# A change to a kernel

A Trainium2 kernel in raw Bass. Each change is traced through the code before it is run; then its result is given, and at the end why.

## The inputs

From the reference program:

~~~python
kernel_name = 'mk_vit_tower_d1_tok_img768_r4_ab8a28'
~~~

The reference program's inputs, by name, type and shape:

~~~text
x: float32 [64, 3, 128, 128]
L0_tok_patch_w: float32 [192, 3, 16, 16]
L0_tok_patch_b: float32 [192]
L0_tok_ln_g: float32 [192]
L0_tok_ln_b: float32 [192]
L0_tok_qkv_w: float32 [192, 576]
L0_tok_qkv_b: float32 [576]
L0_tok_proj_w: float32 [192, 192]
L0_tok_proj_b: float32 [192]
L0_tok_ff1_w: float32 [192, 768]
L0_tok_ff1_b: float32 [768]
L0_tok_ff2_w: float32 [768, 192]
L0_tok_ff2_b: float32 [192]
L0_attn_in_proj_weight: float32 [576, 192]
L0_attn_in_proj_bias: float32 [576]
L0_attn_logit_scale: float32 [12, 1, 1]
L0_attn_head_scale: float32 [12, 1, 1]
L0_attn_out_w: float32 [192, 192]
L0_attn_out_b: float32 [192]
L0_ffn_wq: float32 [192, 192]
L0_ffn_bq: float32 [192]
L0_ffn_wk: float32 [192, 192]
L0_ffn_bk: float32 [192]
L0_ffn_wv: float32 [192, 192]
L0_ffn_bv: float32 [192]
L0_ffn_wo: float32 [192, 192]
L0_ffn_bo: float32 [192]
L0_ffn_ln1_g: float32 [192]
L0_ffn_ln1_b: float32 [192]
L0_ffn_ln2_g: float32 [192]
L0_ffn_ln2_b: float32 [192]
L0_ffn_fc1_w: float32 [768, 192]
L0_ffn_fc1_b: float32 [768]
L0_ffn_fc2_w: float32 [192, 768]
L0_ffn_fc2_b: float32 [192]
L0_ffn_r_ln_g: float32 [192]
L0_ffn_r_ln_b: float32 [192]
L0_ffn_r_in_w: float32 [128, 192]
L0_ffn_r_in_b: float32 [128]
L0_ffn_r_o1_w: float32 [128, 256]
L0_ffn_r_o1_b: float32 [128]
L0_ffn_r_o2_w: float32 [64, 128]
L0_ffn_r_o2_b: float32 [64]
L0_ffn_r_o3_w: float32 [4, 64]
L0_ffn_r_o3_b: float32 [4]
L0_ffn_lra_down: float32 [3, 64, 192]
L0_ffn_lra_up: float32 [3, 192, 64]
~~~

## The kernel

This version passes the check below. Parts that the changes do not touch are left out, as marked.

~~~python
from contextlib import ExitStack
import numpy as np
import concourse.bass as bass
from concourse import mybir
F32 = mybir.dt.float32
F32R = mybir.dt.float32r
I32 = mybir.dt.int32
ALU = mybir.AluOpType
ACT = mybir.ActivationFunctionType
AX = mybir.AxisListType.X
IMAGES, SEQ, DIM, HEADS, MLP = 64, 64, 192, 12, 768
PATCH, CHANNELS = 16, 3
FEATS = CHANNELS * PATCH * PATCH
P = 128
# ... lines 15 to 18 left out
GROUP = 512
TILES = GROUP // P
GROUPS = TOKENS // GROUP
KP = FEATS // P
KM = MLP // P
PART = 256
PARTS = TOKENS // PART
UNITS = 2 * TOKENS // P
UPP = 2 * PART // P
UPG = 8
RHD, RH2, BITS = 128, 64, 2
RANK3 = 192
ROW = DIM + 8
EPS = 1e-5
LOGIT_SCALE_MAX = float(np.log(100.0))
NORM_MIN2 = 1e-24
HIGH_BITS = -(1 << 12)
RSQRT_BITS = 0x5F3759DF
def sweep(engine, turns, lags, body):
    for i in range(lags + 1):
        body(i, lambda lag, i=i: 0 <= i - lag < turns)
    with engine.Fori(lags + 1, turns) as i:
        body(i, lambda lag: True)
    for i in range(turns, turns + lags):
        body(i, lambda lag, i=i: 0 <= i - lag < turns)
def sweep_pairs(engine, turns, lags, body):
    for i in range(2):
        body(i, i, lambda lag, i=i: 0 <= i - lag < turns)
    with engine.Fori(1, turns // 2) as pair:
        for a in range(2):
            body(2 * pair + a, a, lambda lag: True)
    for i in range(turns, turns + lags):
        body(i, i % 2, lambda lag, i=i: 0 <= i - lag < turns)
def wait(engine, sem, value):
    if isinstance(value, int) and value <= 0:
        return
    engine.wait_ge(sem, value)
def waits(engine, *pairs):
    values = [v for _, v in pairs]
    for v in values:
        if not isinstance(v, int):
            engine.compute_val(v)
    for (sem, _), value in zip(pairs, values):
        wait(engine, sem, value)
class Memory:
    def __init__(self, nc, ctx, phase):
        self.nc, self.ctx, self.phase, self.held = nc, ctx, phase, []
        ctx.callback(self.clear)
    def clear(self):
        self.nc.clear_and_free_semaphores(self.held)
        self.nc.all_engine_barrier()
    def sb(self, name, shape, dtype=F32):
        return self.ctx.enter_context(self.nc.sbuf_tensor(f"{self.phase}_{name}", shape, dtype))
    def ps(self, name, shape=(P, 512)):
        return self.ctx.enter_context(self.nc.psum_tensor(f"{self.phase}_{name}", list(shape), F32))
    def sem(self, name):
        self.held.append(self.nc.alloc_semaphore(f"{self.phase}_{name}"))
        return self.held[-1]
# ... lines 77 to 83 stand in the diff
        plan[which].append((dst, src))
        counts[which] += 16
    def chunked(which, name, key, rows, chunks, cols, bias=None):
        w[name] = mem.sb(name, [rows + (bias is not None), chunks, cols])
        take(which, w[name][0:rows, :, :], ins[key].rearrange("(c p) n -> p c n", p=rows))
        if bias:
            take(which, w[name][rows:rows + 1, chunks - 1, :], ins[bias].rearrange("(a n) -> a n", a=1))
    def column(which, name, key, rows, chunks):
        w[name] = mem.sb(name, [rows, chunks])
        take(which, w[name][:, :], ins[key + "_col"])
    def spread(which, name, key, cols):
        w[name] = mem.sb(name, [P, cols])
        take(which, w[name][:, :], ins[key].rearrange("(a n) -> a n", a=1).to_broadcast([P, cols]))
# ... lines 97 to 103 stand in the diff
    plain("patch", "pe", "pe", P, DIM)
    plain("patch", "ident", "ident", P, P)
    chunked("ff", "ff1", "tok_ff1_w", HALF, 2, MLP, "tok_ff1_b")
    chunked("ff", "ff2", "tok_ff2_w", P, KM, DIM)
    column("ff", "ff2_col", "tok_ff2_b", HALF, 2)
    spread("ff", "ff2_b", "tok_ff2_b", DIM)
    chunked("tok", "tok_qkv", "tok_qkv_w", HALF, 2, 3 * DIM, "tok_qkv_b")
    chunked("tok", "tok_proj", "tok_proj_w", HALF, 2, DIM, "tok_proj_b")
    chunked("cos", "cos_qkv", "cos_qkv_w", HALF, 2, 3 * DIM, "cos_qkv_b")
    chunked("cos", "cos_proj", "cos_proj_w", HALF, 2, DIM, "attn_out_b")
    spread("cos", "logit_scale", "logit_scale", HEADS)
    column("cos", "head_scale", "head_scale", HALF, 2)
    plain("ffn", "first_token", "first_token", P, 1)
    chunked("ffn", "r_in_raw", "r_in_w", HALF, 2, RHD)
    chunked("ffn", "ffn_qkv_raw", "ffn_qkv_w", HALF, 2, 3 * DIM)
    chunked("ffn", "fc1_raw", "fc1_w", HALF, 2, MLP)
    chunked("ffn", "ffn_proj", "ffn_proj_w", HALF, 2, DIM, "ffn_bo")
    chunked("ffn", "fc2", "fc2_w", P, KM, DIM)
    spread("ffn", "fc2_b", "ffn_fc2_b", DIM)
    chunked("ffn", "r_o1", "r_o1_w", RHD, 2, RHD)
    column("ffn", "r_o1_b", "ffn_r_o1_b", RHD, 1)
    plain("ffn", "r_o2", "r_o2_w", RHD, RH2)
    column("ffn", "r_o2_b", "ffn_r_o2_b", RH2, 1)
    w["r_o3"] = mem.sb("r_o3", [RH2 + 1, 2 * BITS])
    take("ffn", w["r_o3"][0:RH2, :], ins["r_o3_w"])
    take("ffn", w["r_o3"][RH2:RH2 + 1, :], ins["ffn_r_o3_b"].rearrange("(a n) -> a n", a=1))
    chunked("ffn", "lra_down", "lra_down", HALF, 2, RANK3)
    chunked("ffn", "lra_up", "lra_up", HALF, 2, DIM)
    for name in ("r_ln_g", "r_ln_b", "ln1_g", "ln1_b", "ln2_g", "ln2_b"):
        column("ffn", name, "ffn_" + name, HALF, 2)
    w["fold_bias"] = mem.sb("fold_bias", [1, RHD + 3 * DIM + MLP])
    for at, key, n in ((0, "ffn_r_in_b", RHD), (RHD, "ffn_qkv_b", 3 * DIM), (RHD + 3 * DIM, "ffn_fc1_b", MLP)):
        take("ffn", w["fold_bias"][0:1, at:at + n], ins[key].rearrange("(a n) -> a n", a=1))
    w["done"], w["counts"], w["plan"] = done, counts, plan
def start_loads(engine, w, which):
    for dst, src in w["plan"][which]:
        engine.dma_start(dst, src).then_inc(w["done"][which], 16)
def layer(pe, out, lhs, rhs):
    for n, (a, b) in enumerate(zip(lhs, rhs)):
        last = pe.matmul(out, a, b, start=(n == 0), stop=(n == len(lhs) - 1))
    return last
def split_layer(pe, out, lhs, rhs):
    pairs = [(a[m], b[n]) for a, b in zip(lhs, rhs) for m, n in ((0, 0), (0, 1), (1, 0))]
    for n, (a, b) in enumerate(pairs):
        last = pe.matmul(out, a, b, start=(n == 0), stop=(n == len(pairs) - 1))
    return last
def split(dve, x, masked, high, low, steps, n):
    dve.tensor_scalar(masked.bitcast(I32), x.bitcast(I32), HIGH_BITS, None, ALU.bitwise_and).then_inc(steps, 1)
    wait(dve, steps, n + 1)
    dve.tensor_copy(high, masked).then_inc(steps, 1)
    return dve.tensor_tensor(low, x, masked, ALU.subtract)
def split_weights(dve, w, name, steps):
    for c in range(2):
        last = split(dve, *(w[x][0:HALF + c, c, :] for x in (name, "masked", f"{name}_high", f"{name}_low")), steps, 2 * c)
    return last
def split_chunk(high, low, k):
    return [(high[0:HALF + c, c, span(k, P)], low[0:HALF + c, c, span(k, P)]) for c in range(2)]
def split_halves(x):
    return [(x[0:HALF + c, 0, c, :], x[0:HALF + c, 1, c, :]) for c in range(2)]
def halves(x, cols):
    return [x[0:HALF, 0, cols], x[0:HALF + 1, 1, cols]]
def span(n, size):
    return slice(n * size, (n + 1) * size)
def patch_phase(nc, w, patches, x1_dram, y_dram):
    with ExitStack() as ctx:
        mem = Memory(nc, ctx, "patch")
        raw = mem.sb("raw", [P, 2, KP, GROUP])
        xr = mem.sb("xr", [P, TILES, DIM])
        stats = mem.sb("stats", [P, TILES, 6])
        mv = mem.sb("mv", [P, TILES, 2])
        vare = mem.sb("vare", [P, TILES])
        power = mem.sb("power", [P, TILES])
        rstd = mem.sb("rstd", [P, TILES])
        posb = mem.sb("posb", [P, DIM])
        xn = mem.sb("xn", [P, TILES, DIM])
        xg = mem.sb("xg", [P, TILES, DIM])
        x1 = mem.sb("x1", [P, TILES, DIM])
        xm = mem.sb("xm", [HALF, GROUP])
        xT = mem.sb("xT", [HALF + 1, 2, 2, GROUP], F32R)
        hT = mem.sb("hT", [P, KM, GROUP])
        y = mem.sb("y", [P, TILES, DIM])
        yT = mem.sb("yT", [HALF, 2, GROUP])
        ps_patch = [mem.ps(f"ps_patch{i}") for i in range(2)]
        ps_t = [mem.ps(f"ps_t{i}") for i in range(2)]
        ps_h = [mem.ps(f"ps_h{i}") for i in range(2)]
        ps_y = [mem.ps(f"ps_y{i}") for i in range(2)]
        raw_loaded = mem.sems("raw_loaded", 2)
        const_set = mem.sem("const_set")
        posb_set = mem.sem("posb_set")
        patched = mem.sem("patched")
        evacuated = mem.sem("evacuated")
        counted = mem.sem("counted")
        measured = mem.sem("measured")
        varied = mem.sem("varied")
        rooted = mem.sem("rooted")
        normed = mem.sem("normed")
        gained = mem.sem("gained")
        placed = mem.sem("placed")
        turned = mem.sem("turned")
        weight_step = mem.sem("weight_step")
        weight_split = mem.sem("weight_split")
        xt_step = mem.sem("xt_step")
        xt_ready = mem.sem("xt_ready")
        hidden = mem.sem("hidden")
        gelued = mem.sem("gelued")
        y_summed = mem.sem("y_summed")
        y_copied = mem.sem("y_copied")
        y_turned = mem.sem("y_turned")
        y_ready = mem.sem("y_ready")
        x1_stored = mem.sem("x1_stored")
        y_stored = mem.sem("y_stored")
# ... lines 215 to 222 stand in the diff
                        wait(sp, patched, TILES * (i - 1))
                        sp.dma_start(raw[:, par, :, :], patches[i]).then_inc(raw_loaded[par], 16)
                    if isinstance(i, int) and i == 1:
                        for which in ("tok", "cos", "ffn"):
                            start_loads(sp, w, which)
                    if active(1):
                        wait(sp, placed, TILES * i)
                        sp.dma_start(x1_dram[i - 1], x1[:, :, :]).then_inc(x1_stored, 16)
                sweep_pairs(sp, GROUPS, 1, turn)
                sp.wait_ge(x1_stored, 16 * GROUPS)
# ... lines 233 to 242 stand in the diff
                            for t in range(TILES):
# ... lines 244 to 255 stand in the diff
                        wait(pe, xt_ready, 2 * i)
                        for k in range(KM):
                            if k < 2:
                                wait(pe, y_ready, 2 * (i - 1))
                            else:
                                wait(pe, gelued, KM * (i - 1) + k - 1)
# ... lines 262 to 271 stand in the diff
                                last = pe.transpose(ps_h[c][0:HALF, span(t, P)], y[:, t, span(c, HALF)], w["ident"][:, :])
                        last.then_inc(y_turned, 1)
                sweep_pairs(pe, GROUPS, 1, turn)
            @block.scalar
            def _(act):
                act.wait_ge(w["done"]["ff"], w["counts"]["ff"])
                def turn(i, par, active):
                    if active(1):
                        for k in range(KM):
                            wait(act, hidden, KM * (i - 1) + k + 1)
                            act.activation(hT[:, k, :], ps_h[k % 2][:, :], ACT.Gelu_apprx_tanh).then_inc(gelued, 1)
                        for t in range(TILES):
                            wait(act, y_summed, TILES * (i - 1) + t + 1)
                            wait(act, y_turned, i - 1)
                            act.activation(y[:, t, :], ps_y[t % 2][:, 0:DIM], ACT.Copy).then_inc(y_copied, 1)
                        for c in range(2):
                            wait(act, y_turned, i)
                            wait(act, y_stored, 32 * (i - 1))
                            act.activation(yT[:, c, :], ps_h[c][0:HALF, :], ACT.Identity,
                                           bias=w["ff2_col"][:, c:c + 1]).then_inc(y_ready, 1)
                        wait(act, y_ready, 2 * i)
                        for a in range(2):
                            act.dma_start(y_dram[2 * (i - 1) + a], yT[:, :, span(a, PART)]).then_inc(y_stored, 16)
                sweep_pairs(act, GROUPS, 1, turn)
            @block.gpsimd
            def _(pool):
                pool.memset(power[:, :], -0.5).then_inc(const_set, 1)
                pool.wait_ge(w["done"]["patch"], w["counts"]["patch"])
                pool.tensor_tensor(posb[:, :], w["ln_b"][:, :], w["pe"][:, :], ALU.add).then_inc(posb_set, 1)
                pool.wait_ge(const_set, 2)
                pool.wait_ge(posb_set, 1)
                def turn(i, par, active):
                    if active(0):
                        wait(pool, varied, i + 1)
                        pool.tensor_tensor(rstd[:, :], vare[:, :], power[:, :], ALU.pow).then_inc(rooted, 1)
                        for t in range(TILES):
                            wait(pool, normed, TILES * i + t + 1)
                            pool.tensor_tensor(xg[:, t, :], xn[:, t, :], w["ln_g"][:, :], ALU.mult).then_inc(gained, 1)
                        wait(pool, x1_stored, 16 * i)
                        wait(pool, turned, 2 * i)
                        for t in range(TILES):
                            wait(pool, gained, TILES * i + t + 1)
                            pool.tensor_tensor(x1[:, t, :], xg[:, t, :], posb[:, :], ALU.add).then_inc(placed, 1)
                sweep_pairs(pool, GROUPS, 1, turn)
            @block.vector
            def _(dve):
# ... lines 318 to 324 stand in the diff
                            wait(dve, hidden, KM * (i - 1))
                            wait(dve, xt_ready, 2 * (i - 1) + c)
# ... lines 327 to 339 stand in the diff
                        wait(dve, gained, TILES * i)
                        for t in range(TILES):
                            dve.tensor_scalar(xn[:, t, :], xr[:, t, :], mv[:, t, 0:1], rstd[:, t:t + 1],
                                              ALU.subtract, ALU.mult).then_inc(normed, 1)
                    if isinstance(i, int) and i == 0:
                        dve.wait_ge(w["done"]["ff"], w["counts"]["ff"])
                        split_weights(dve, w, "ff1", weight_step).then_inc(weight_split, 1)
                sweep_pairs(dve, GROUPS, 1, turn)
def attention_phase(nc, w, kind, x_src, res_dram, out_dram, big):
    cos = kind == "cos"
    qkv_w = w[{"tok": "tok_qkv", "cos": "cos_qkv", "ffn": "ffn_qkv"}[kind]]
    proj_w = w[{"tok": "tok_proj", "cos": "cos_proj", "ffn": "ffn_proj"}[kind]]
    loaded = w["done"][kind], w["counts"][kind]
    L_S, L_V, L_VCOPY = (9, 6, 8) if cos else (4, 5, 5)
    L_SUM, L_T, L_PV = L_S + 1, L_S + 3, L_S + 4
    L_PROJ = L_PV + 1
    L_N = 6
    row = ROW if kind == "ffn" else DIM
    score_scale = 1.0 if cos else float(HD) ** -0.5
    Q0, K0, V0 = 0, DIM, 2 * DIM
    with ExitStack() as ctx:
        mem = Memory(nc, ctx, kind)
        xT = mem.sb("xT", [HALF + 1, 2, 2, PART])
        qkT = mem.sb("qkT", [P, 2, 4, PART])
        kmask = mem.sb("kmask", [P, 2, 2, HH, PART])
        vblk = mem.sb("vblk", [P, 2, 4, HH, 2 * HD])
        rowmax = mem.sb("rowmax", [P, 2, HH])
        shifted = mem.sb("shifted", [P, 2, HH, SEQ])
        probs = mem.sb("probs", [P, 4, HH, SEQ])
        total = mem.sb("total", [P, 2, HH])
        rtotal = mem.sb("rtotal", [P, 2, HH])
        probsT = mem.sb("probsT", [P, 2, 3, P])
        if cos:
            qk = mem.sb("qk", [P, 2, 2 * DIM])
            square = mem.sb("square", [P, 2, 2 * DIM])
            norm2 = mem.sb("norm2", [P, 2, 2 * HEADS])
            floor2 = mem.sb("floor2", [P, 2, 2 * HEADS])
            rnorm = mem.sb("rnorm", [P, 2, 2 * HEADS])
            half_sq = mem.sb("half_sq", [P, 2, 2 * HEADS])
            product = mem.sb("product", [P, 2, 2 * HEADS])
            squares = mem.sb("squares", [P, 2, 2 * HEADS])
            parts = mem.sb("parts", [P, 2, 2 * HEADS])
            factor = mem.sb("factor", [P, 2, 2 * HEADS])
            minus_half = mem.sb("minus_half", [P, 2, 2 * HEADS])
            three_halves = mem.sb("three_halves", [P, 2, 2 * HEADS])
            scaled = mem.sb("scaled", [P, 2, 2 * HEADS])
            qk_scale = mem.sb("qk_scale", [P, 2, 2 * HEADS])
            scale_min = mem.sb("scale_min", [P, HEADS])
            gain = mem.sb("gain", [P, 2 * HEADS])
            qkn = mem.sb("qkn", [P, 2, 2 * DIM])
        else:
            oT = mem.sb("oT", [HALF + 1, 2, 2, P])
            res = mem.sb("res", [P, 2, 2, row])
            outb = mem.sb("outb", [P, 2, 2, DIM])
# ... lines 394 to 449 left out
        with nc.Block() as block:
            @block.sync
            def _(sp):
# ... lines 453 to 463 left out
                def step(i, u, active):
                    lag, at = (7, 0) if cos else (0, 1)
                    j, par, _, r = part(i, u, lag)
                    if active(lag) and r == at:
                        waits(sp, (qk_ready if cos else k_ready, 2 * j + 2 if cos else j + 1), (scored, UPP * (j - 1)))
                        for h in range(HH):
                            rows = span(h, HD)
                            sp.dma_start(kmask[rows, par, :, h, :], qkT[rows, par, 2:4, :]).then_inc(kmask_loaded[par], 16)
                    if not cos:
                        j, par, _, r = part(i, u, L_PROJ + 1)
                        if active(L_PROJ + 1) and r == UPP - 1:
                            wait(sp, out_ready, 2 * (j + 1))
                            sp.dma_start(out_dram[j], outb[:, par, :, :]).then_inc(stored[par], 16)
                            if not (isinstance(j, int) and j + 2 >= PARTS):
                                load_res(j + 2, par)
                    j, par, _, r = part(i, u, L_V)
                    if active(L_V) and r == 0 and not (isinstance(j, int) and j + 2 >= PARTS):
# ... lines 481 to 486 left out
            def _(pe):
                pe.wait_ge(*loaded)
                pe.wait_ge(const_set, 5)
                def project_part(out, cols, par, into):
                    for m in range(2):
                        c0 = cols + m * HALF
                        last = layer(pe, out[0:HALF, span(m, PART)],
# ... lines 494 to 496 left out
                def step(i, u, active):
                    if active(L_S):
# ... lines 499 to 504 left out
                        for a in range(2):
                            cols = slice(t * P + a * SEQ, t * P + (a + 1) * SEQ)
                            last = pe.matmul(ps_s[ring][span(a, SEQ), 0:HH * SEQ], qkT[:, par, c, cols],
                                             kmask[:, par, c, :, cols], start=True, stop=True)
                        last.then_inc(scored, 1)
                    if active(L_T):
# ... lines 511 to 513 left out
                        for b in range(3):
                            last = pe.transpose(ps_pt[ring][:, span(b, P)],
# ... lines 516 to 519 left out
                    if cos and active(L_N) and r == 0:
                        for t in range(2):
                            wait(pe, qkn_ready, 2 * j + t + 1)
                            wait(pe, qk_copied, 2 * min(j + 1, PARTS - 1) + t + 1 if isinstance(j, int) else 2 * (j + 1) + t + 1)
                            for m in range(4):
                                last = pe.transpose(ps_x[t][0:HALF, span(m, P)], qkn[:, t, span(m, HALF)], w["ident"][:, :])
# ... lines 526 to 535 left out
                    if active(L_V) and r == 0:
                        if cos:
                            wait(pe, v_ready, j)
                        else:
                            wait(pe, k_ready, min(j + 2, PARTS) if isinstance(j, int) else j + 2)
                        for a in range(4):
                            for odd in range(2):
                                c0 = V0 + odd * HALF
                                last = layer(pe, ps_v[span(odd, SEQ), span(a, HALF)],
                                             [xT[0:HALF, par, 0, span(a, SEQ)], xT[0:HALF + 1, par, 1, span(a, SEQ)]],
                                             [qkv_w[0:HALF, 0, c0:c0 + HALF], qkv_w[0:HALF + 1, 1, c0:c0 + HALF]])
                        last.then_inc(v_mm, 1)
                    if active(L_PV):
# ... lines 549 to 555 left out
                        for a in range(2):
                            for b in range(3):
                                last = pe.matmul(ps_o[span(b, 2 * HD), c * P + a * SEQ:c * P + (a + 1) * SEQ],
                                                 vblk[:, par, 2 * t + a, 3 * c + b, :], probsT[:, ring, b, span(a, SEQ)],
# ... lines 560 to 562 left out
                    if active(0) and cos and r == 0:
                        wait(pe, x_loaded[par], 16 * (before + 1))
                        for t in range(2):
                            wait(pe, qk_ready, 2 * (j - 2) + t + 1 if not (isinstance(j, int) and j < 2) else 0)
                            wait(pe, qk_copied, 2 * (j - 1) + t + 1 if not (isinstance(j, int) and j < 1) else 0)
                            layer(pe, ps_x[t][:, 0:2 * DIM], [xT[0:HALF, par, 0, span(t, P)], xT[0:HALF + 1, par, 1, span(t, P)]],
                                  [qkv_w[0:HALF, 0, 0:2 * DIM], qkv_w[0:HALF + 1, 1, 0:2 * DIM]]).then_inc(qk_mm, 1)
                    if not cos and active(L_PROJ):
                        j, par, before, r = part(i, u, L_PROJ)
                        if r % 2:
# ... lines 573 to 575 left out
                            layer(pe, ps_r[:, 0:DIM], [oT[0:HALF, t, 0, :], oT[0:HALF + 1, t, 1, :]],
# ... lines 577 to 579 left out
            def _(act):
# ... lines 581 to 583 left out
                def step(i, u, active):
# ... lines 585 to 595 left out
                    if active(0) and cos and r == 1:
                        for t in range(2):
                            wait(act, qk_mm, 2 * j + t + 1)
                            wait(act, norm_summed, 2 * (j - 1) + t + 1 if not (isinstance(j, int) and j == 0) else 0)
                            act.activation(square[:, t, :], ps_x[t][:, 0:2 * DIM], ACT.Square).then_inc(squared, 1)
                            wait(act, qkn_ready, 2 * (j - 1) + t + 1 if not (isinstance(j, int) and j == 0) else 0)
# ... lines 602 to 621 left out
                    if cos and active(L_N) and r == 0:
                        for t in range(2):
# ... lines 624 to 627 left out
                            act.activation(qkT[0:HALF, par, :, span(t, P)],
                                           ps_x[t][0:HALF, :].rearrange("p (c t) -> p c t", c=4), ACT.Copy).then_inc(qk_ready, 1)
                    j, par, before, r = part(i, u, L_VCOPY)
                    if active(L_VCOPY) and r == 0:
                        wait(act, v_mm, j + 1)
                        wait(act, mixed, UPP * (j - 1))
                        for odd in range(2):
                            last = act.activation(vblk[span(odd, SEQ), par, :, :, span(odd, HD)],
                                                   ps_v[span(odd, SEQ), 0:4 * HALF].rearrange("p (a b d) -> p a b d", a=4, d=HD),
# ... lines 637 to 640 left out
            def _(pool):
# ... lines 642 to 645 left out
                def newton_step(n):
# ... lines 647 to 650 left out
                    pool.tensor_tensor(factor[:, :, :], parts[:, :, :], three_halves[:, :, :], ALU.add).then_inc(refined, 1)
# ... lines 652 to 669 left out
            def _(dve):
# ... lines 671 to 682 left out
                def step(i, u, active):
                    if not cos:
                        j, par, before, r = part(i, u, L_PROJ + 1)
                        if active(L_PROJ + 1) and r % 2:
# ... lines 687 to 690 left out
                            if kind == "tok":
                                dve.tensor_tensor(outb[:, par, t, :], ps_r[:, 0:DIM], res[:, par, t, :], ALU.add).then_inc(out_ready, 1)
                            else:
                                dve.scalar_tensor_tensor(outb[:, par, t, :], ps_r[:, 0:DIM], res[:, par, t, DIM:DIM + 1],
                                                         res[:, par, t, 0:DIM], ALU.mult, ALU.add).then_inc(out_ready, 1)
# ... lines 696 to 704 left out
                    if active(L_SUM):
                        n, ring = UPG * i + (u - L_SUM), (u - L_SUM) % 2
                        wait(dve, exped, n + 1)
                        dve.tensor_reduce(total[:, ring, :], probs[:, (u - L_SUM) % 4, :, :], AX, ALU.add).then_inc(summed, 1)
# ... lines 709 to 712 left out
                    if cos and active(0) and r == 1:
                        for t in range(2):
                            wait(dve, squared, 2 * j + t + 1)
                            dve.tensor_reduce(norm2[:, t, :], square[:, t, :].rearrange("p (h d) -> p h d", d=HD), AX,
                                              ALU.add).then_inc(norm_summed, 1)
# ... lines 718 to 722 left out
                        dve.tensor_scalar(rnorm[:, :, :].bitcast(I32), floor2[:, :, :].bitcast(I32), -0.5, float(RSQRT_BITS),
                                          ALU.mult, ALU.add).then_inc(guessed, 1)
                    j, par, before, r = part(i, u, 4)
                    if cos and active(4) and r == 0:
# ... lines 727 to 735 left out
                        dve.scalar_tensor_tensor(qk_scale[:, :, :], product[:, :, :], 1.5, scaled[:, :, :],
                                                 ALU.add, ALU.mult).then_inc(newton, 1)
                        wait(dve, newton, n + NS)
                        for t in range(2):
                            wait(dve, qk_copied, 2 * j + t + 1)
                            wait(dve, qkt, 2 * (j - 1) + t + 1 if not (isinstance(j, int) and j == 0) else 0)
# ... lines 742 to 752 left out
def mlp_phase(nc, w, x2_dram, h_dram, big):
    with ExitStack() as ctx:
        mem = Memory(nc, ctx, "mlp")
# ... lines 756 to 759 left out
        hT = mem.sb("hT", [P, KM, GROUP])
        h = mem.sb("h", [P, TILES, DIM])
        stats = mem.sb("stats", [P, TILES, 6])
        mv = mem.sb("mv", [P, TILES, 2])
# ... lines 764 to 778 left out
        gelued = mem.sem("gelued")
        summed = mem.sem("summed")
        added = mem.sem("added")
        counted, measured = mem.sem("counted"), mem.sem("measured")
        varied, rooted = mem.sem("varied"), mem.sem("rooted")
        normed = mem.sem("normed")
# ... lines 785 to 787 left out
        with nc.Block() as block:
# ... lines 789 to 800 left out
            def _(pe):
                pe.wait_ge(const_set, 2)
                def turn(i, active):
                    if active(1):
                        wait(pe, xt_ready, 2 * i)
                        for k in range(KM):
                            wait(pe, gelued, KM * (i - 1) + k - 1)
                            split_layer(pe, ps_h[k % 2][:, :], split_chunk(w["ff1_high"], w["ff1_low"], k), split_halves(xT)).then_inc(hidden, 1)
                    if active(2):
                        wait(pe, normed, i - 1)
                        for c in range(2):
                            wait(pe, u_ready, 2 * (i - 3) + c + 1 if not (isinstance(i, int) and i < 3) else 0)
                            for t in range(TILES):
                                last = pe.transpose(ps_u[c][0:HALF, span(t, P)], un[:, t, span(c, HALF)], w["ident"][:, :])
                            last.then_inc(u_turned, 1)
                    if active(0):
                        wait(pe, x2_loaded, 16 * (i + 1))
                        for c in range(2):
                            wait(pe, xt_ready, 2 * (i - 1) + c + 1 if not (isinstance(i, int) and i < 1) else 0)
                            for t in range(TILES):
                                last = pe.transpose(ps_t[c][0:HALF, span(t, P)], x2[:, t, span(c, HALF)], w["ident"][:, :])
                            last.then_inc(turned, 1)
                    if active(1):
                        wait(pe, gelued, KM * i)
                        for t in range(TILES):
                            wait(pe, added, TILES * (i - 1) + t - 1)
                            layer(pe, ps_f[t % 2][:, 0:DIM], [hT[:, k, span(t, P)] for k in range(KM)],
                                  [w["ff2"][:, k, :] for k in range(KM)]).then_inc(summed, 1)
                sweep(pe, GROUPS, 2, turn)
            @block.scalar
            def _(act):
                def turn(i, active):
                    if active(1):
                        for k in range(KM):
                            wait(act, hidden, KM * (i - 1) + k + 1)
                            wait(act, summed, TILES * (i - 1))
                            act.activation(hT[:, k, :], ps_h[k % 2][:, :], ACT.Gelu_apprx_tanh).then_inc(gelued, 1)
# ... lines 838 to 845 left out
            def _(pool):
                pool.memset(power[:, :], -0.5).then_inc(const_set, 1)
                pool.wait_ge(const_set, 2)
                def turn(i, active):
                    if active(1):
                        wait(pool, x2_loaded, 16 * i)
                        wait(pool, added, TILES * (i - 1))
                        pool.tensor_tensor(x2b[:, :, :], x2[:, :, :],
                                           w["ff2_b"][:, :].unsqueeze(1).to_broadcast([P, TILES, DIM]), ALU.add).then_inc(biased, 1)
# ... lines 855 to 858 left out
            def _(dve):
                dve.memset(xT[HALF:HALF + 1, 0, :, :].bitcast(F32), 1.0)
                dve.memset(xT[HALF:HALF + 1, 1, :, :].bitcast(F32), 0.0).then_inc(const_set, 1)
                def turn(i, active):
                    if active(0):
                        for c in range(2):
                            wait(dve, turned, 2 * i + c + 1)
                            wait(dve, hidden, KM * i)
# ... lines 867 to 869 left out
                    if active(1):
                        wait(dve, biased, i)
                        wait(dve, h_stored, 16 * (i - 1))
                        for t in range(TILES):
                            n = TILES * (i - 1) + t + 1
                            wait(dve, summed, n)
                            dve.tensor_tensor(h[:, t, :], ps_f[t % 2][:, 0:DIM], x2b[:, t, :], ALU.add).then_inc(added, 1)
                            wait(dve, added, n)
                            dve.bn_stats(stats[:, t, :], h[:, t, :]).then_inc(counted, 1)
                            dve.drain()
                            dve.bn_aggr(mv[:, t, :], stats[:, t, :]).then_inc(measured, 1)
                        wait(dve, measured, TILES * i)
                        dve.tensor_scalar(vare[:, :], mv[:, :, 1], EPS, None, ALU.add).then_inc(varied, 1)
                        wait(dve, rooted, i)
                        wait(dve, u_turned, 2 * (i - 1))
                        for t in range(TILES):
                            last = dve.tensor_scalar(un[:, t, :], h[:, t, :], mv[:, t, 0:1], rstd[:, t:t + 1],
                                                     ALU.subtract, ALU.mult)
                        last.then_inc(normed, 1)
                sweep(dve, GROUPS, 2, turn)
def fold_phase(nc, w):
    jobs = (("r_in", "r_ln", RHD, 0), ("ffn_qkv", "ln1", 3 * DIM, RHD), ("fc1", "ln2", MLP, RHD + 3 * DIM))
    pieces = [(name, norm, a, min(a + 512, n), at) for name, norm, n, at in jobs for a in range(0, n, 512)]
    with ExitStack() as ctx:
        mem = Memory(nc, ctx, "fold")
# ... lines 895 to 900 left out
        with nc.Block() as block:
            @block.tensor
            def _(pe):
                pe.wait_ge(w["done"]["ffn"], w["counts"]["ffn"])
                for (name, norm, a, b, at), bank in zip(pieces, banks):
                    raw = w[name + "_raw"]
                    layer(pe, bank[0:1, 0:b - a], [w[norm + "_b"][:, c:c + 1] for c in range(2)],
                          [raw[:, c, a:b] for c in range(2)]).then_inc(shifted, 1)
            @block.vector
            def _(dve):
                dve.wait_ge(w["done"]["ffn"], w["counts"]["ffn"])
                dve.wait_ge(w["done"]["cos"], w["counts"]["cos"])
# ... lines 913 to 919 left out
                for n, (name, norm, a, b, at) in enumerate(pieces):
                    dve.wait_ge(shifted, n + 1)
                    dve.tensor_tensor(bias_row[0:1, at + a:at + b], banks[n][0:1, 0:b - a], w["fold_bias"][0:1, at + a:at + b],
                                      ALU.add).then_inc(rowed, 1)
# ... lines 924 to 930 left out
def router_phase(nc, w, big, h_dram, h4_dram, z_dram, bits_dram, zn_dram):
    with ExitStack() as ctx:
        mem = Memory(nc, ctx, "router")
# ... lines 934 to 936 left out
        stats = mem.sb("stats", [P, TILES, 6])
        mv = mem.sb("mv", [P, TILES, 2])
# ... lines 939 to 965 left out
        counted, measured = mem.sem("counted"), mem.sem("measured")
# ... lines 967 to 982 left out
        with nc.Block() as block:
            @block.sync
            def _(sp):
                def turn(i, active):
# ... lines 987 to 994 left out
                    if active(2):
                        wait(sp, znt_ready, 2 * (i - 1))
                        for a in range(2):
                            sp.dma_start(zn_dram[2 * (i - 2) + a], znT[0:HALF, :, span(a, PART)]).then_inc(zn_stored, 16)
# ... lines 999 to 1007 left out
            def _(pe):
                pe.wait_ge(const_set, 5)
                def turn(i, active):
                    if active(4):
                        wait(pe, mean_ready, i - 3)
                        wait(pe, h1_ready, i - 4)
                        layer(pe, ps_1[:, :].rearrange("p (b n) -> p b n", n=SEQ), [w["r_o1"][:, 0, :], w["r_o1"][:, 1, :]],
                              [eT[:, :].rearrange("p (b n) -> p b n", n=SEQ),
                               emean[:, :].unsqueeze(2).to_broadcast([P, 8, SEQ])]).then_inc(h1_mm, 1)
                    if active(1):
                        wait(pe, o_ready, 2 * i)
                        for t in range(TILES):
                            wait(pe, added, TILES * (i - 1) + t - 1)
                            layer(pe, ps_a[t % 2][:, 0:DIM], halves(oT, span(t, P)),
                                  [w["cos_proj"][0:HALF, 0, :], w["cos_proj"][0:HALF + 1, 1, :]]).then_inc(projected, 1)
                    if active(3):
                        wait(pe, znt_ready, 2 * (i - 2))
                        wait(pe, e_ready, i - 3)
                        layer(pe, ps_e[:, :], [w["r_in"][0:HALF, 0, :], w["r_in"][0:HALF + 1, 1, :]],
# ... lines 1027 to 1031 left out
                    if active(2):
                        wait(pe, zn_ready, i - 1)
                        for c in range(2):
                            wait(pe, znt_ready, 2 * (i - 3) + c + 1 if not (isinstance(i, int) and i < 3) else 0)
                            for t in range(TILES):
                                last = pe.transpose(ps_t[c][0:HALF, span(t, P)], zn[:, t, span(c, HALF)], w["ident"][:, :])
                            last.then_inc(turned, 1)
                    if active(4):
                        wait(pe, h2_ready, i - 3)
                        wait(pe, route_step, RS * (i - 4))
                        for t in range(TILES):
                            last = pe.matmul(ps_l[:, span(t, 2 * BITS)], h2[:, span(t, P)], w["r_o3"][:, :], start=True, stop=True)
# ... lines 1044 to 1085 left out
            def _(dve):
# ... lines 1087 to 1091 left out
                def turn(i, active):
                    if active(1):
                        wait(dve, h_loaded, 16 * i)
                        wait(dve, h4_stored, 16 * (i - 1))
                        for t in range(TILES):
                            n = TILES * (i - 1) + t + 1
                            wait(dve, projected, n)
                            dve.tensor_tensor(h4[:, t, :], ps_a[t % 2][:, 0:DIM], h[:, t, :], ALU.add).then_inc(added, 1)
                            wait(dve, added, n)
                            dve.bn_stats(stats[:, t, :], h4[:, t, :]).then_inc(counted, 1)
                            dve.drain()
                            dve.bn_aggr(mv[:, t, :], stats[:, t, :]).then_inc(measured, 1)
                        wait(dve, measured, TILES * i)
                        dve.tensor_scalar(vare[:, :], mv[:, :, 1], EPS, None, ALU.add).then_inc(varied, 1)
                    if active(3):
                        wait(dve, e_ready, i - 2)
                        dve.tensor_reduce(esum[:, :], eT[:, :].rearrange("p (b n) -> p b n", n=SEQ)[:, :, 1:SEQ], AX, ALU.add).then_inc(e_summed, 1)
# ... lines 1109 to 1111 left out
                    if active(1):
                        wait(dve, rooted, i)
                        dve.tensor_tensor(varz[:, :], mv[:, :, 1], rstd[:, :], ALU.mult).then_inc(var_step, 1)
# ... lines 1115 to 1117 left out
                        dve.tensor_scalar(varz3[:, :], varz2[:, :], EPS, None, ALU.add).then_inc(var_step, 1)
                        wait(dve, z_stored, 16 * (i - 1))
                        for t in range(TILES):
                            dve.tensor_scalar(z[:, t, :], h4[:, t, :], mv[:, t, 0:1], rstd[:, t:t + 1],
# ... lines 1122 to 1128 left out
                    if active(4):
# ... lines 1130 to 1145 left out
                        dve.scalar_tensor_tensor(beat[:, :, 1], beat[:, :, 0], 1.0, both[:, :], ALU.add, ALU.add).then_inc(select_step, 1)
# ... lines 1147 to 1150 left out
def last_phase(nc, w, h5_dram, bits_dram, h4_dram, out_dram):
    with ExitStack() as ctx:
        mem = Memory(nc, ctx, "last")
# ... lines 1154 to 1158 left out
        stats = mem.sb("stats", [P, TILES, 6])
        mv = mem.sb("mv", [P, TILES, 2])
# ... lines 1161 to 1166 left out
        hT = mem.sb("hT", [P, KM, GROUP])
# ... lines 1168 to 1180 left out
        counted, measured = mem.sem("counted"), mem.sem("measured")
        varied, rooted = mem.sem("varied"), mem.sem("rooted")
        normed = mem.sem("normed")
# ... lines 1184 to 1188 left out
        hidden, gelued = mem.sem("hidden"), mem.sem("gelued")
# ... lines 1190 to 1199 left out
        with nc.Block() as block:
            @block.sync
            def _(sp):
                def turn(i, active):
                    if active(0):
                        wait(sp, normed, i)
# ... lines 1206 to 1220 left out
            def _(pe):
                pe.wait_ge(const_set, 2)
                def transposes(source, into, rows=HALF):
                    for c in range(2):
                        for t in range(TILES):
                            last = pe.transpose(ps_t[c][0:rows, span(t, P)], source[:, t, span(c, HALF)], w["ident"][:, :])
                        last.then_inc(into, 1)
                def second(i, t):
                    wait(pe, biased, TILES * (i - 2) + t - 1)
                    layer(pe, ps_f[t % 2][:, 0:DIM], [hT[:, k, span(t, P)] for k in range(KM)],
                          [w["fc2"][:, k, :] for k in range(KM)]).then_inc(summed, 1)
                def turn(i, active):
                    if active(2):
                        wait(pe, weight_split, 1)
                        wait(pe, xt_ready, 2 * (i - 1))
                        for k in range(KM):
                            wait(pe, gelued, KM * (i - 2) + k - 1)
                            split_layer(pe, ps_h[k % 2][:, :], split_chunk(w["fc1_high"], w["fc1_low"], k), split_halves(xT)).then_inc(hidden, 1)
                    if active(3):
                        wait(pe, out_ready, TILES * (i - 2))
                        wait(pe, dt_ready, 2 * (i - 3))
                        wait(pe, xt_ready, 2 * (i - 1) if not isinstance(i, int) else 2 * min(i - 1, GROUPS))
                        transposes(out, o_turned)
                    if active(2):
                        wait(pe, gelued, KM * (i - 1))
                        second(i, 0)
                    if active(1):
                        wait(pe, normed, i)
                        wait(pe, ot_ready, 2 * (i - 2))
                        if isinstance(i, int):
                            wait(pe, dt_ready, 2 * (i - 3))
                        transposes(xn, turned)
                    if active(3):
                        wait(pe, ot_ready, 2 * (i - 2))
                        for t in range(TILES):
# ... lines 1256 to 1260 left out
                            layer(pe, ps_d[t % 2][:, 0:RANK3], [outT[:, c, span(t, P)] for c in range(2)],
# ... lines 1262 to 1265 left out
                    if active(3):
                        wait(pe, down_ready, TILES * (i - 2))
                        wait(pe, xt_ready, 2 * i if not isinstance(i, int) else 2 * min(i, GROUPS))
# ... lines 1269 to 1271 left out
                    if active(3):
                        wait(pe, dt_ready, 2 * (i - 2))
                        for t in range(TILES):
                            if t >= 2:
                                wait(pe, fin_ready, TILES * (i - 3) + t - 1)
                            layer(pe, ps_d[t % 2][:, 0:DIM], [downT[:, c, span(t, P)] for c in range(2)],
# ... lines 1278 to 1280 left out
            def _(act):
                def turn(i, active):
                    if active(2):
                        for k in range(KM):
                            wait(act, hidden, KM * (i - 2) + k + 1)
                            wait(act, summed, TILES * (i - 2))
                            act.activation(hT[:, k, :], ps_h[k % 2][:, :], ACT.Gelu).then_inc(gelued, 1)
# ... lines 1288 to 1298 left out
            def _(pool):
                pool.memset(power[:, :], -0.5).then_inc(const_set, 1)
                pool.wait_ge(const_set, 2)
                def turn(i, active):
# ... lines 1303 to 1305 left out
                    if active(3):
# ... lines 1307 to 1309 left out
                        pool.tensor_tensor(base[:, :, :], h4[:, :, :], out[:, :, :], ALU.add).then_inc(based, 1)
                sweep(pool, GROUPS, 3, turn)
            @block.vector
            def _(dve):
# ... lines 1314 to 1316 left out
                def add_bits(i, t):
                    n = TILES * (i - 2) + t + 1
                    wait(dve, summed, n)
                    dve.tensor_tensor(ffb[:, t % 2, :], ps_f[t % 2][:, 0:DIM], w["fc2_b"][:, :], ALU.add).then_inc(biased, 1)
# ... lines 1321 to 1325 left out
                    dve.scalar_tensor_tensor(out[:, t, :], ffb[:, t % 2, :], bits[:, t, 1:2], h5r[:, t, :],
                                             ALU.mult, ALU.add).then_inc(out_ready, 1)
                def turn(i, active):
                    if active(1):
                        wait(dve, h5_loaded, 16 * i)
                        for t in range(TILES):
                            n = TILES * (i - 1) + t + 1
                            dve.bn_stats(stats[:, t, :], h5[:, t, :]).then_inc(counted, 1)
                            dve.drain()
                            dve.bn_aggr(mv[:, t, :], stats[:, t, :]).then_inc(measured, 1)
                        wait(dve, measured, TILES * i)
                        dve.tensor_scalar(vare[:, :], mv[:, :, 1], EPS, None, ALU.add).then_inc(varied, 1)
                        wait(dve, rooted, i)
                        wait(dve, turned, 2 * (i - 1))
                        for t in range(TILES):
                            last = dve.tensor_scalar(xn[:, t, :], h5[:, t, :], mv[:, t, 0:1], rstd[:, t:t + 1],
                                                     ALU.subtract, ALU.mult)
                        last.then_inc(normed, 1)
# ... lines 1344 to 1355 left out
                    if active(1):
                        for c in range(2):
                            wait(dve, turned, 2 * (i - 1) + c + 1)
                            wait(dve, hidden, KM * (i - 1))
# ... lines 1360 to 1365 left out
                    if active(3):
                        wait(dve, based, i - 2)
                        wait(dve, stored, 16 * (i - 3))
                        for t in range(TILES):
                            wait(dve, upped, TILES * (i - 3) + t + 1)
                            dve.tensor_tensor(fin[:, t, :], ps_d[t % 2][:, 0:DIM], base[:, t, :], ALU.add).then_inc(fin_ready, 1)
                sweep(dve, GROUPS, 3, turn)
def vit_tower(nc, ins, out, scratch):
# ... lines 1374 to 1376 left out
    with ExitStack() as ctx:
        mem = Memory(nc, ctx, "weights")
# ... lines 1379 to 1384 left out
        patch_phase(nc, w, ins["patches"], tiles4(s["x1"]), s["y"])
        attention_phase(nc, w, "tok", lambda j: s["y"][j], tiles2(s["x1"]), tiles2(s["x2"]), None)
# ... lines 1387 to 1392 left out
        attention_phase(nc, w, "ffn", lambda j: s["zn"][j], tiles2(s["zb"]), tiles2(s["h5"]), None)
# ... lines 1394 to 1406 left out
def lay_out(inputs):
    x = {k.replace("L0_", ""): np.asarray(v) for k, v in inputs.items()}
    side = x["x"].shape[2] // PATCH
    tokens = x["x"].reshape(IMAGES, CHANNELS, side, PATCH, side, PATCH).transpose(1, 3, 5, 0, 2, 4).reshape(KP, P, GROUPS, GROUP)
# ... lines 1411 to 1414 left out
    a = {
        "patches": tokens.transpose(2, 1, 0, 3),
        "patch_w": x["tok_patch_w"].reshape(DIM, FEATS).T,
# ... lines 1418 to 1453 left out
~~~

## The check

Each version is built for the chip and then run in the instruction-level simulator with its race detector on. The run must end, and the outputs must be finite and agree with the reference within bounds. A version can fail by a data race, a semaphore race, a deadlock, NaN or inf, wrong values, a read of memory that it has not written, or a refusal by the build. The simulator fills memory that was never written with NaN and refuses most reads of bytes that still belong to an earlier tile.

## Change 1, to the kernel above

~~~diff
--- before.py
+++ after.py
@@ -77,7 +77,7 @@
     def sems(self, name, n):
         return [self.sem(f"{name}{i}") for i in range(n)]
 def load_weights(nc, mem, w, ins):
-    done = {k: mem.sem(f"loaded_{k}") for k in ("patch", "ff", "tok", "cos", "ffn")}
+    done = {k: mem.sem(f"loaded_{k}") for k in ("patch_w", "patch", "ff", "tok", "cos", "ffn")}
     counts = dict.fromkeys(done, 0)
     plan = {k: [] for k in done}
     def take(which, dst, src):
@@ -97,7 +97,7 @@
     def plain(which, name, key, rows, cols):
         w[name] = mem.sb(name, [rows, cols])
         take(which, w[name][:, :], ins[key])
-    chunked("patch", "patch_w", "patch_w", P, KP, DIM)
+    chunked("patch_w", "patch_w", "patch_w", P, KP, DIM)
     spread("patch", "patch_b", "tok_patch_b", DIM)
     spread("patch", "ln_g", "tok_ln_g", DIM)
     spread("patch", "ln_b", "tok_ln_b", DIM)
@@ -215,8 +215,9 @@
         with nc.Block() as block:
             @block.sync
             def _(sp):
+                start_loads(sp, w, "patch_w")
+                sp.dma_start(raw[:, 0, :, :], patches[0]).then_inc(raw_loaded[0], 16)
                 start_loads(sp, w, "patch")
-                sp.dma_start(raw[:, 0, :, :], patches[0]).then_inc(raw_loaded[0], 16)
                 start_loads(sp, w, "ff")
                 def turn(i, par, active):
                     if active(0) and not (isinstance(i, int) and i == 0):
@@ -233,10 +234,20 @@
                 sp.wait_ge(y_stored, 32 * GROUPS)
             @block.tensor
             def _(pe):
-                pe.wait_ge(w["done"]["patch"], w["counts"]["patch"])
+                pe.wait_ge(w["done"]["patch_w"], w["counts"]["patch_w"])
                 pe.wait_ge(const_set, 2)
+                def patch_tile(i, par, t):
+                    wait(pe, evacuated, TILES * i + t - 1)
+                    layer(pe, ps_patch[t % 2][:, 0:DIM],
+                          [raw[:, par, k, span(t, P)] for k in range(KP)],
+                          [w["patch_w"][:, k, :] for k in range(KP)]).then_inc(patched, 1)
                 def turn(i, par, active):
-                    if active(1):
+                    if active(0):
+                        wait(pe, raw_loaded[par], 16 * (i // 2 + 1) if isinstance(i, int) else 8 * (i - par) + 16)
+                        patch_tile(i, par, 0)
+                        patch_tile(i, par, 1)
+                    if active(1):
+                        wait(pe, w["done"]["patch"], w["counts"]["patch"])
                         wait(pe, placed, TILES * i)
                         for c in range(2):
                             wait(pe, xt_ready, 2 * (i - 2) + c + 1 if not (isinstance(i, int) and i < 2) else 0)
@@ -244,12 +255,8 @@
                                 last = pe.transpose(ps_t[c][0:HALF, span(t, P)], x1[:, t, span(c, HALF)], w["ident"][:, :])
                             last.then_inc(turned, 1)
                     if active(0):
-                        wait(pe, raw_loaded[par], 16 * (i // 2 + 1) if isinstance(i, int) else 8 * (i - par) + 16)
-                        for t in range(TILES):
-                            wait(pe, evacuated, TILES * i + t - 1)
-                            layer(pe, ps_patch[t % 2][:, 0:DIM],
-                                  [raw[:, par, k, span(t, P)] for k in range(KP)],
-                                  [w["patch_w"][:, k, :] for k in range(KP)]).then_inc(patched, 1)
+                        patch_tile(i, par, 2)
+                        patch_tile(i, par, 3)
                     if active(1):
                         wait(pe, w["done"]["ff"], w["counts"]["ff"])
                         wait(pe, weight_split, 1)
@@ -262,10 +269,12 @@
                             split_layer(pe, ps_h[k % 2][:, :], split_chunk(w["ff1_high"], w["ff1_low"], k), split_halves(xT)).then_inc(hidden, 1)
                         for t in range(TILES):
                             wait(pe, y_copied, TILES * (i - 1) + t - 1)
-                            if t == 0:
-                                wait(pe, gelued, KM * i)
-                            layer(pe, ps_y[t % 2][:, 0:DIM], [hT[:, k, span(t, P)] for k in range(KM)],
-                                  [w["ff2"][:, k, :] for k in range(KM)]).then_inc(y_summed, 1)
+                            for k in range(KM):
+                                if t == 0:
+                                    wait(pe, gelued, KM * (i - 1) + k + 1)
+                                last = pe.matmul(ps_y[t % 2][:, 0:DIM], hT[:, k, span(t, P)], w["ff2"][:, k, :],
+                                                 start=(k == 0), stop=(k == KM - 1))
+                            last.then_inc(y_summed, 1)
                         for t in range(TILES):
                             wait(pe, y_copied, TILES * (i - 1) + t + 1)
                             for c in range(2):
@@ -318,7 +327,18 @@
                 dve.memset(xT[HALF:HALF + 1, 0, :, :].bitcast(F32), 1.0)
                 dve.memset(xT[HALF:HALF + 1, 1, :, :].bitcast(F32), 0.0).then_inc(const_set, 1)
                 dve.wait_ge(w["done"]["patch"], w["counts"]["patch"])
+                def measure(i, t):
+                    wait(dve, normed, TILES * i)
+                    wait(dve, patched, TILES * i + t + 1)
+                    dve.tensor_tensor(xr[:, t, :], ps_patch[t % 2][:, 0:DIM], w["patch_b"][:, :], ALU.add).then_inc(evacuated, 1)
+                    wait(dve, evacuated, TILES * i + t + 1)
+                    dve.bn_stats(stats[:, t, :], xr[:, t, :]).then_inc(counted, 1)
+                    dve.drain()
+                    dve.bn_aggr(mv[:, t, :], stats[:, t, :]).then_inc(measured, 1)
                 def turn(i, par, active):
+                    if active(0):
+                        measure(i, 0)
+                        measure(i, 1)
                     if active(1):
                         for c in range(2):
                             wait(dve, turned, 2 * (i - 1) + c + 1)
@@ -327,13 +347,8 @@
                             split(dve, ps_t[c][0:HALF, :], xm[:, :], xT[0:HALF, 0, c, :], xT[0:HALF, 1, c, :],
                                   xt_step, 4 * (i - 1) + 2 * c).then_inc(xt_ready, 1)
                     if active(0):
-                        for t in range(TILES):
-                            wait(dve, patched, TILES * i + t + 1)
-                            dve.tensor_tensor(xr[:, t, :], ps_patch[t % 2][:, 0:DIM], w["patch_b"][:, :], ALU.add).then_inc(evacuated, 1)
-                            wait(dve, evacuated, TILES * i + t + 1)
-                            dve.bn_stats(stats[:, t, :], xr[:, t, :]).then_inc(counted, 1)
-                            dve.drain()
-                            dve.bn_aggr(mv[:, t, :], stats[:, t, :]).then_inc(measured, 1)
+                        measure(i, 2)
+                        measure(i, 3)
                         wait(dve, measured, TILES * i + TILES)
                         dve.tensor_scalar(vare[:, :], mv[:, :, 1], EPS, None, ALU.add).then_inc(varied, 1)
                         wait(dve, rooted, i + 1)
~~~

### Trace

1. The diff, hunk by hunk.
   - `load_weights`: a sixth semaphore `loaded_patch_w`, with its own count and plan list.
   - `chunked("patch_w", ...)`: the `patch_w` load moves to that group.
   - SP: order becomes patch_w load, `raw[:, 0]`, patch group, ff group.
   - PE start: waits on `patch_w`, not `patch`. `patch_tile` is defined; tiles 0 and 1 go before the x1 transposes, and the `patch` wait moves into `active(1)`.
   - PE: tiles 2 and 3 come after the transposes.
   - PE second layer: per-k `gelued` waits at t == 0, with explicit `pe.matmul` start/stop into `ps_y`.
   - DVE: `measure` is defined with a new wait on `normed`; tiles 0 and 1 go before the xT split, 2 and 3 after it.

2. Load groups. `counts = dict.fromkeys(done, 0)` and `plan` derive from `done`, so `patch_w` gets both. `chunked` with no bias makes one `take`, count 16. `start_loads(sp, w, "patch_w")` runs once. PE waits for 16, the full increment of the only DMA on it. `w["patch_w"]` is a tile name in `w`, while `done["patch_w"]` is a different dictionary; no key collides. The loop `for which in ("tok", "cos", "ffn")` is untouched. `w["done"]` users look up by name. Closed.

3. Readers that relied on the `patch` wait. On PE, `patch_tile` reads `raw` and `patch_w`; `ident` is first read in `active(1)`, after `wait(pe, w["done"]["patch"], w["counts"]["patch"])`. On DVE, `patch_b` is read after `dve.wait_ge(w["done"]["patch"], ...)`, which is kept. Pool keeps its own wait for `ln_g`, `ln_b`, `pe`. Later phases read `ident` on PE, which has waited by then. Does anybody else read `patch_w`? Only PE among the printed lines. Closed.

4. Patch tiles on PE against PSUM. `patch_tile(i, par, t)` waits `evacuated >= 4i + t - 1`. For i=0: t=0 and t=1 give values ≤ 0 and return; t=2 waits 1, t=3 waits 2. For i=1, t=0 waits 3 (tile 2 of group 0 evacuated from `ps_patch[0]`), t=1 waits 4. Each bank is reused only after its own previous tile is evacuated. `raw[par]` is waited for before tile 0; tiles 2 and 3 read the same slot. SP reloads the slot after `patched >= 4(i-1)`, the last tile of the group it replaces; SP's group i reuses the slot of i-2, whose last `patched` is 4(i-1). Closed.

5. Deadlock question: PE order in turn i is patch 0,1 of group i; transposes of group i-1 (need `placed >= 4i`); patch 2,3; ff1 and ff2 of group i-1. DVE order is measure 0,1 of group i; split of group i-1; measure 2,3; variance, `rooted`, four normalisations.
   - i=0: PE tiles 0,1, then tile 2 waits `evacuated` 1. DVE measure 0,1 give it; nothing lies between. DVE measures 2,3, signals `varied` 1, Pool gives `rooted`, DVE normalises. Then DVE waits ff and splits weights.
   - Pool's group 0: `normed` 1..4, `x1_stored` 0, `turned` 0, then `placed` 4.
   - i=1: PE tile 0 waits `evacuated` 3, already met. DVE measure(1,0) waits `normed` 4, met by its own earlier instructions, and `patched` 5. PE tile 1 waits `evacuated` 4. Transposes wait `placed` 4, reached by Pool without help from turn 1. `turned` 1,2 follow. DVE's split waits `turned` 2(i-1)+c+1 and `hidden` 0. PE tile 2 waits `evacuated` 5, from measure(1,0), earlier on DVE. DVE's `measure(1,2)` waits `patched` 7; PE gives that before ff1.
   - PE ff1 waits `xt_ready` 2, from the split. `weight_split` comes from DVE at the end of turn 0. No cycle.
   - i=2: the split needs `hidden >= 6`; PE finishes ff1 of group 0 in turn 1, before its turn 2. Pool group 1 waits `turned` 2, given in PE turn 1. Closed.
   - Last turn, i=GROUPS: only `active(1)` runs; `placed` 4·GROUPS comes from Pool's last group.

6. Overwrites by the earlier measure. `measure(i, 0)` writes `xr[:, 0]`, whose last readers are DVE's own normalisations of group i-1: `wait(dve, normed, TILES * i)` covers them, with `normed` 4 per group. It also covers `mv` and `rstd` reads; `stats` is read by `bn_aggr` of the earlier group, followed by `measured` waits. `mv` is read also by the `vare` instruction, waited for through `varied`, Pool's `rooted`, and DVE's `rooted` wait. For tiles 2 and 3 the wait is already satisfied. Was such a wait present before? The old order had none printed, so this one strengthens. At i=0 it returns.

7. Register forms. In the loop i is an expression `2 * pair + a`; `TILES * i + t - 1` is one too, as the old code had. `16 * (i // 2 + 1) if isinstance(i, int) else 8 * (i - par) + 16` is unchanged. The constant `w["counts"]["patch"]` is an int; within a loop a wait on a constant that is past stays true. `wait` on a semaphore held by the weights memory does no clear here.

8. Same-engine neighbours on DVE. `dve.drain()` between `bn_stats` and `bn_aggr` stays. Between measure 1's `bn_aggr` and the split: `split` reads `ps_t`, writes `xm`, disjoint from `stats`, `mv`. Is `mv` complete before `vare`? `wait(dve, measured, TILES * i + TILES)` counts all four. `xm` of consecutive splits: the next c's masked write follows the previous subtract; it waits `xt_ready` 2(i-1)+c, so c=1 waits 1 for i=1. For i=2, c=0 waits 2. Kept.

9. Second layer per k. Previously tile t=0 waited `gelued` 6i, all six. Now k waits 6(i-1)+k+1: i=1 gives 1..6; at i=2, 7..12. ACT increments `gelued` in k order, so `hT[:, k]` is complete when read. Tiles 1 to 3 follow k=5's wait. `ps_y[0]` before t=0 waits `y_copied` 4(i-1)-1, the earlier tile 2 evacuated. Does anything else lean on that wait? `ps_h` is next written by y transposes, into `ps_h[c]`; they come after tile 3's matmuls, hence after `gelued` 6i. ACT overwrites `hT` in turn i+1 with `hidden` 6i+1; PE issues that ff1 after reading `hT` in order, and matmuls complete in program order by the Trainium skill's TensorE page, so `hidden` implies the earlier reads are over.

10. Does an open `ps_y` group with waits inside clash with other writes? No other PE matmul lies between its k steps. The flags `start=(k == 0)`, `stop=(k == KM - 1)` equal `layer`'s. The PSUM page says `first_mm` clears its own bank; `ps_y[0]`, `ps_y[1]`, `ps_h` and `ps_patch` have one 2 KiB bank each: 8 tensors of [P, 512] fp32 fill 8 banks. ACT reads `ps_h[k % 2]` while PE writes `ps_y[0]`: different banks.

11. `ps_patch` banks against DVE: PE writes tile 1 in bank 1 while DVE reads bank 0; tile 2 in bank 0 waits `evacuated` 1. Transposes into `ps_t[c]` wait `xt_ready` 2(i-2)+c+1: at i=2, c=0 waits 1, the split of group 0. Ordered.

12. x1 and SP: SP's x1 store waits `placed` 4i, Pool's overwrite waits `x1_stored` and `turned`. Pool's `xn` is overwritten by DVE after `gained` 4i, unchanged. Pool's `rstd` write for group i waits `varied` i+1, which DVE gives after `normed` 4i was waited. DVE's `vare` rewrite follows `rooted` i. SP order: at turn 1, its raw load waits `patched` 0, so it starts at once; no dependence on PE's new order.

13. Semaphore count: one more held and cleared by `Memory.clear`. Each phase frees its own, and the patch phase holds about 28; one more stays below the 256 on the core, of which some are reserved. No new SBUF bytes.

14. Forecast. No step left an open fault. The riskiest new access is `measure(i, 0)` writing `xr` and `mv` ahead of the split, closed by `wait(dve, normed, TILES * i)`; next is the per-k `hT` read, closed by `wait(pe, gelued, KM * (i - 1) + k + 1)`. The version should pass.

Verdict before the run: it passes the check (chance of passing: 88 in 100).

### Result

The version passed the check.

## Why change 1 passed

A near version failed with a data race:

~~~text
RaceCondition: Single-core race (core 0)
WRITE(patch_xr) without proper synchronization with prior op READ(patch_xr) which is DVE instruction #45, but this WRITE is only synchronized with DVE instructions through #44.
[cut]
~~~

From that version to this one:

~~~diff
--- before.py
+++ after.py
@@ -329,4 +329,5 @@
                 dve.wait_ge(w["done"]["patch"], w["counts"]["patch"])
                 def measure(i, t):
+                    wait(dve, normed, TILES * i)
                     wait(dve, patched, TILES * i + t + 1)
                     dve.tensor_tensor(xr[:, t, :], ps_patch[t % 2][:, 0:DIM], w["patch_b"][:, :], ALU.add).then_inc(evacuated, 1)
~~~

The place most easily broken is the first write of `measure(i, 0)`: `dve.tensor_tensor(xr[:, t, :], ps_patch[t % 2][:, 0:DIM], ...)`. It now comes before the xT split, while the previous group's normalisations read `xr` on the same engine: `dve.tensor_scalar(xn[:, t, :], xr[:, t, :], ...).then_inc(normed, 1)`.

In the earlier order the first evacuation followed `wait(dve, turned, 2 * (i - 1) + c + 1)`. That wait implied `normed` 4i through a chain: PE waits `placed`, Pool waits `gained`, and Pool waits `normed`. Moving tiles 0 and 1 ahead of the split removes that cover. `patched` does not replace it, because patch tiles 0 and 1 of group i do not wait for the normalisations of group i-1. The earlier `evacuated` and `rooted` waits come before the normalisations.

`wait(dve, normed, TILES * i)` restores the order directly. For i=1 it waits for 4, which is all four reads of group 0.

The near version lacked only this line. Its message names a WRITE and a prior READ of `patch_xr`, ordered through DVE #44 but not #45. The pair is likely `measure(2, 0)` against the first normalisation of group 1. Group 0's normalisations are followed in turn 0 by the weight split, whose waits on `weight_step` come before `measure(1, 0)`. Counting DVE's instructions from 1 without waits and drains puts group 1's `vare` at #44 and its first normalisation at #45. The rule comes from the message: being on the same DVE queue did not count as ordering between that read and the later write. The same wait also covers the normalisations' reads of `mv`.

On a chip. No chip run of this version is shown, and a pass in the simulator leaves that open.

The trace in hindsight. Step 6 decided it, with the right line.

Step 6 is false in "The old order had none printed, so this one strengthens": the old order had `wait(dve, turned, 2 * (i - 1) + c + 1)` ahead of the evacuation, which implied `normed` 4i. The new wait replaces that cover, as the near version's race shows.

Step 13 is imprecise in "holds about 28": the printed patch phase allocates 26 semaphores (2 for `raw_loaded` and 24 single ones); the six load semaphores belong to the weights memory.

The pass settles, for the simulator, the deadlock trace of step 5 and the per-k reads of `hT` in step 9.

To carry over. When work on one DVE queue moves ahead of a block that waits on other engines, check which earlier reads that block's waits ordered indirectly, and whether a direct wait such as the one on `normed` now covers each buffer the moved work overwrites.
